# A change to a kernel

A Trainium2 kernel in raw Bass. Each change is traced through the code before it is run; then its result is given, and at the end why.

## The inputs

From the reference program:

~~~python
kernel_name = 'mk_conv_seq_d1_conv_nchw256_r4_8e952e'
~~~

The reference program's inputs, by name, type and shape:

~~~text
x: float32 [32, 64, 16, 16]
L0_conv_dw0_w: float32 [64, 1, 3, 3]
L0_conv_dw0_s: float32 [64]
L0_conv_dw0_b: float32 [64]
L0_conv_f0_w1: float32 [128, 64, 1, 1]
L0_conv_f0_s1: float32 [128]
L0_conv_f0_b1: float32 [128]
L0_conv_f0_w2: float32 [64, 128, 1, 1]
L0_conv_f0_s2: float32 [64]
L0_conv_f0_b2: float32 [64]
L0_conv_wq: float32 [64, 64]
L0_conv_wkv: float32 [128, 64]
L0_conv_pos: float32 [1, 49, 64]
L0_conv_scale_p: float32 [1, 1, 64]
L0_conv_dwc_w: float32 [16, 1, 5, 5]
L0_conv_dwc_b: float32 [16]
L0_conv_proj_w: float32 [64, 64]
L0_conv_proj_b: float32 [64]
L0_conv_dw1_w: float32 [64, 1, 3, 3]
L0_conv_dw1_s: float32 [64]
L0_conv_dw1_b: float32 [64]
L0_conv_f1_w1: float32 [128, 64, 1, 1]
L0_conv_f1_s1: float32 [128]
L0_conv_f1_b1: float32 [128]
L0_conv_f1_w2: float32 [64, 128, 1, 1]
L0_conv_f1_s2: float32 [64]
L0_conv_f1_b2: float32 [64]
~~~

## The kernel

This version passes the check below.

~~~python
from contextlib import ExitStack
import numpy as np
import concourse.bass as bass
from concourse import mybir
F32 = mybir.dt.float32
ALU = mybir.AluOpType
ACT = mybir.ActivationFunctionType
AX_X = mybir.AxisListType.X
B, C, HW, HID = 32, 64, 16, 128
NH, HD, WR = 4, 16, 7
PX = HW * HW
NG = 8
GP = 2
GC = GP * PX
TOK = WR * HW
NT = 5
TC = 2 * C
PITCH = HW + 1
PROWS = 2 * HW + 1
PADDED = 3 + (PROWS + 2) * PITCH
EPS = 1e-6
CONSTS = [("ident", 128), ("mask_band", 128), ("mask_bot", 128), ("bot_sel", 64), ("head_mask", 64),
          ("win_band", 3), ("win_bot", 6), ("pos_sel", 256), ("pad_sel", 256), ("s1", WR * 35)]
WEIGHTS = [("dw0w", 9), ("dw0s", 1), ("dw0b", 1), ("dw1w", 9), ("dw1s", 1), ("dw1b", 1),
           ("f0b1", 1), ("f0s1", 1), ("f0b2", 1), ("f0s2", 1), ("f1b1", 1), ("f1s1", 1), ("f1b2", 1), ("f1s2", 1),
           ("scale", 1), ("dwcb", 1), ("projb", 1), ("dwcw", 16), ("pos", 64),
           ("w1_0", 128), ("w1_1", 128), ("w2_0", 128), ("w2_1", 128), ("wqk", 128), ("wv", 128), ("proj", 128)]
def columns(table):
    at, out = 0, {}
    for name, n in table:
        out[name] = (at, at + n)
        at += n
    return out, at
CCOL, CTOT = columns(CONSTS)
WCOL, WTOT = columns(WEIGHTS)
def shape_constants():
    c = np.zeros((128, CTOT), np.float32)
    def put(name):
        a, b = CCOL[name]
        return c[:, a:b]
    put("ident")[:] = np.eye(128)
    tok = np.arange(128)
    band_ok = tok < TOK
    wx = np.minimum(tok % HW // WR, 2)
    n_band = tok // HW * WR + tok % HW - WR * wx
    pair, low = tok // 64, tok % 64
    bot_ok = low >= 32
    n_bot = (low // HW - 2) * WR + tok % HW - WR * wx
    same = wx[:, None] == wx[None]
    put("mask_band")[:] = same & band_ok[:, None] & band_ok[None]
    put("mask_bot")[:] = same & bot_ok[:, None] & bot_ok[None] & (pair[:, None] == pair[None])
    real = np.flatnonzero(bot_ok)
    put("bot_sel")[real, np.arange(64)] = 1
    put("head_mask")[:] = (tok[:, None] % C // HD) == (np.arange(C)[None] % NH)
    put("win_band")[:] = (wx[:, None] == np.arange(3)[None]) & band_ok[:, None]
    for j in range(2):
        put("win_bot")[:, 3 * j:3 * j + 3] = (wx[:, None] == np.arange(3)[None]) & (bot_ok & (pair == j))[:, None]
    for k, (n_of, ok) in enumerate([(n_band, band_ok), (n_bot, bot_ok)]):
        for p in np.flatnonzero(ok):
            put("pos_sel")[n_of[p], 128 * k + p] = 1
            for n in range(WR * WR):
                if (wx[p] == 2 and n % WR >= 2) or (k == 1 and n // WR >= 2):
                    put("pad_sel")[n, 128 * k + p] = 1
    s1 = put("s1").reshape(128, WR, 35)
    for dy in range(5):
        for dx in range(5):
            for y_out in range(WR):
                y_in = y_out + dy - 2
                if 0 <= y_in < WR:
                    s1[dy * 5 + dx, y_out, y_in * 5 + dx] = 1
    s2 = np.zeros((35, HW, TOK), np.float32)
    for y in range(WR):
        for dx in range(5):
            for x_out in range(HW):
                x_in = x_out + dx - 2
                if 0 <= x_in < HW and min(x_in // WR, 2) == min(x_out // WR, 2):
                    s2[y * 5 + dx, x_out, y * HW + x_in] = 1
    return c, s2.reshape(35, HW * TOK)
class Count:
    def __init__(self, sem):
        self.sem, self.n = sem, 0
    def mark(self, ins):
        ins.then_inc(self.sem, 1)
        self.n += 1
        return self.n
def window_block_kernel(nc, x, weights, consts, s2_in, out):
    PE_TAPS = [[0, 2], [0, 2, 6]]
    TAPS = [[t for t in range(9) if t not in PE_TAPS[s]] for s in range(2)]
    x_v = x.rearrange("(g j a) c h w -> g (a c) j (h w)", j=GP, a=2)
    out_v = out.rearrange("(g j a) c h w -> g (a c) j (h w)", j=GP, a=2)
    with ExitStack() as ctx:
        def sb(name, *shape):
            return ctx.enter_context(nc.sbuf_tensor(name, list(shape), F32))
        def sem(name):
            return ctx.enter_context(nc.semaphore(name))
        ps = ctx.enter_context(nc.psum_tensor("ps", [128, 8 * 512], F32))
        def bank(k, n=1):
            return ps[:, 512 * k:512 * (k + n)]
        P_DW, P_H, P_QK, P_V = 0, 1, 3, 6
        cst = sb("cst", 128, CTOT)
        wts = sb("wts", 128, WTOT)
        s2 = sb("s2", 35, HW * TOK)
        def cc(name, p=128):
            a, b = CCOL[name]
            return cst[0:p, a:b]
        def ww(name, p=128):
            a, b = WCOL[name]
            return wts[0:p, a:b]
        ident = cc("ident")
        xin = sb("xin", 128, NG, GC)
        xp = sb("xp", 128, 2, PADDED)
        acc = sb("acc", 128, 2, PROWS * HW)
        x1 = sb("x1", 128, 2, GC)
        hid = sb("hid", 128, 2, 2, GC)
        x2 = sb("x2", 128, NG, GC)
        dwf = sb("dwf", 128, 2, 9)
        diag = sb("diag", 128, 5, 128)
        w1s = sb("w1s", 128, 2, 128)
        w2s = sb("w2s", 64, 2, 128)
        w1t = sb("w1t", 128, 2, 2, 128)
        w2t = sb("w2t", 128, 2, C)
        wqks = sb("wqks", 128, 128)
        wqk = sb("wqk_bd", 128, 4, C)
        wv = sb("wv_bd", 128, 2, C)
        projt = sb("projt", 128, 2, C)
        projc = sb("projc", 128, 1)
        sp = sb("sp", 128, 12)
        inv = sb("inv", 128, 1)
        dinv = sb("dinv", 64, 64)
        ones = sb("ones", 64, 128)
        bc = sb("bc", 128, C)
        etile = sb("etile", 128, 2, C)
        pose = sb("pose", 128, NT, 2, C)
        kpad = sb("kpad", 49, 6, C)
        kpn = sb("kpn", 49, 4)
        padrhs = sb("padrhs", 49, 8, C)
        tqk = sb("tqk", 128, 2, NT, 2 * TC)
        kraw = sb("kraw", 128, NT, TC)
        sq = sb("sq", 128, NT, 2 * TC)
        t3 = sb("t3", 128, 2, NT, 2 * TC)
        s6 = sb("s6", 128, NT, 2 * TC)
        nrm = sb("nrm", 128, 4, 20)
        foc = sb("foc", 128, 2, 20)
        kf = sb("kf", 128, NT, TC)
        vband = sb("vband", 128, NG, 8, C)
        vbot = sb("vbot", 128, NG, 2, C)
        vmb = sb("vmb", 128, 3, 8, C)
        vmt = sb("vmt", 128, 6, 2, C)
        kv = sb("kv", 128, 18, C)
        prod = sb("prod", 128, NT, TC)
        den = sb("den", 128, 5, 40)
        q2 = sb("q2", 128, NT, TC)
        qt = sb("qt", 128, GP, PX)
        y = sb("y", 128, NG, GC)
        rrow = sb("rrow", 35, WR, HD)
        tband = sb("tband", TOK, HD, TOK)
        tbot = sb("tbot", 128, HD, 64)
        fmband = sb("fmband", TOK, NG * 8, C)
        fmbot = kv[0:64, 0:NG * 2, :]
        w_in, c_in, s2_arrived = sem("w_in"), sem("c_in"), sem("s2_arrived")
        x_in = [sem(f"x_in{g}") for g in range(NG)]
        zeroed = sem("zeroed")
        xp_ready, dw_ps, x1_ready = sem("xp_ready"), sem("dw_ps"), sem("x1_ready")
        h_ps, h_ready, f_ps, res_ready = sem("h_ps"), sem("h_ready"), sem("f_ps"), sem("res_ready")
        qk_ps, v_ps, tq_ready, kraw_ready, tk_ready = sem("qk_ps"), sem("v_ps"), sem("tq_ready"), sem("kraw_ready"), sem("tk_ready")
        krelu_ready = sem("krelu_ready")
        sq_ready, t3_ready, s6_ready = sem("sq_ready"), sem("t3_ready"), sem("s6_ready")
        ratio_ready, foc_ready, kf_ready = sem("ratio_ready"), sem("foc_ready"), sem("kf_ready")
        v_ready, vm_ready = sem("v_ready"), sem("vm_ready")
        kv_ps, kv_ready, ks_ps, prod_ready, q2_ready = sem("kv_ps"), sem("kv_ready"), sem("ks_ps"), sem("prod_ready"), sem("q2_ready")
        qt_ps, qt_ready, y_ps, y_ready = sem("qt_ps"), sem("qt_ready"), sem("y_ps"), sem("y_ready")
        fm_ps, fm_act, fm_dve = sem("fm_ps"), sem("fm_act"), sem("fm_dve")
        tp_ps, ysum_ready, pj_ps = sem("tp_ps"), sem("ysum_ready"), sem("pj_ps")
        stored = sem("stored")
        act_set, pe_set, dve_set = sem("act_set"), sem("pe_set"), sem("dve_set")
        dve_step = sem("dve_step")
        NFM = 10
        block = ctx.enter_context(nc.Block())
        def padded(m):
            v = xp[:, m % 2, 1 + PITCH:1 + PITCH + GP * (HW + 1) * PITCH]
            return v.rearrange("p (j h w) -> p j h w", j=GP, w=PITCH)[:, :, 0:HW, 0:HW]
        def tap_rows(m, tap):
            dy, dx = tap // 3 - 1, tap % 3 - 1
            at = 1 + (1 + dy) * PITCH + dx
            return xp[:, m % 2, at:at + PROWS * PITCH].rearrange("p (r w) -> p r w", w=PITCH)[:, :, 0:HW]
        def fm_chunk(c):
            if c < 8:
                src = ps[0:TOK, 512 * c:512 * c + 512].rearrange("p (d s h) -> p s d h", d=2, h=NH)
                dst = fmband[:, :, 8 * c:8 * c + 8].rearrange("p s (d h) -> p s d h", h=NH)
            else:
                src = ps[0:64, 512 * (c - 8):512 * (c - 8) + 512].rearrange("p (d s h) -> p s d h", d=8, h=NH)
                dst = fmbot[:, :, 32 * (c - 8):32 * (c - 8) + 32].rearrange("p s (d h) -> p s d h", h=NH)
            return src, dst
        def take_fm(eng, c):
            eng.wait_ge(fm_ps, c + 1)
            src, dst = fm_chunk(c)
            if c % 2:
                eng.activation(dst, src, ACT.Copy).then_inc(fm_act, 1)
            else:
                eng.tensor_copy(dst, src).then_inc(fm_dve, 1)
        def shifted(m, tap):
            dy, dx = tap // 3 - 1, tap % 3 - 1
            at = 1 + (1 + dy) * PITCH + dx
            full = xp[:, m % 2, :]
            return bass.AP(full.tensor, full.offset + at, [list(full.ap[0]), [(HW + 1) * PITCH, GP], [PITCH, HW], [1, HW]])
        @block.sync
        def _(eng):
            eng.dma_start(wts[:, :], weights).then_inc(w_in, 16)
            for g in range(NG):
                eng.dma_start(xin[:, g, :].rearrange("p (j n) -> p j n", j=GP), x_v[g]).then_inc(x_in[g], 16)
            for g in range(NG):
                eng.wait_ge(res_ready, NG + g + 1)
                eng.dma_start(out_v[g], xin[:, g, :].rearrange("p (j n) -> p j n", j=GP)).then_inc(stored, 16)
            eng.wait_ge(stored, 16 * NG)
        @block.gpsimd
        def _(eng):
            eng.memset(xp[:, :, :], 0.0).then_inc(zeroed, 1)
            eng.memset(w1t[:, :, :, :], 0.0).then_inc(zeroed, 1)
            eng.memset(wqk[:, :, :], 0.0).then_inc(zeroed, 1)
            eng.memset(wv[:, :, :], 0.0).then_inc(zeroed, 1)
            eng.memset(projt[:, :, :], 0.0).then_inc(zeroed, 1)
            eng.memset(ones[:, :], 1.0).then_inc(zeroed, 1)
            eng.memset(tbot[:, :, :], 0.0).then_inc(zeroed, 1)
            eng.wait_ge(c_in, 16)
            eng.wait_ge(dve_set, 8)
            for g in range(NG):
                eng.wait_ge(krelu_ready, g + 1)
                if g >= 2:
                    eng.wait_ge(t3_ready, g - 1)
                    eng.wait_ge(sq_ready, g - 1)
                eng.tensor_tensor(tqk[:, g % 2, :, TC:2 * TC].rearrange("p t (a c) -> p t a c", a=2),
                                  kraw[:, :, :].rearrange("p t (a c) -> p t a c", a=2),
                                  etile[:, :, :].unsqueeze(1).broadcast_to([128, NT, 2, C]), ALU.add).then_inc(tk_ready, 1)
                eng.wait_ge(v_ready, 2 * (g + 1))
                if g >= 1:
                    eng.wait_ge(kv_ps, g)
                for w in range(3):
                    eng.tensor_scalar(vmb[:, w, :, :], vband[:, g, :, :], cc("win_band")[:, w:w + 1], 0.0,
                                      ALU.mult, ALU.add)
                for w in range(6):
                    last = eng.tensor_scalar(vmt[:, w, :, :], vbot[:, g, :, :], cc("win_bot")[:, w:w + 1], 0.0,
                                             ALU.mult, ALU.add)
                last.then_inc(vm_ready, 1)
                eng.wait_ge(sq_ready, g + 1)
                eng.wait_ge(tk_ready, g + 1)
                if g >= 2:
                    eng.wait_ge(q2_ready, g - 1)
                eng.tensor_tensor(t3[:, g % 2, :, :], sq[:, :, :], tqk[:, g % 2, :, :], ALU.mult).then_inc(t3_ready, 1)
        @block.scalar
        def _(eng):
            eng.dma_start(cst[:, :], consts).then_inc(c_in, 16)
            eng.dma_start(s2[:, :], s2_in).then_inc(s2_arrived, 16)
            eng.wait_ge(dve_set, 1)
            eng.activation(sp[:, 1:2], sp[:, 0:1], ACT.Exp, scale=-1.0).then_inc(act_set, 1)
            eng.wait_ge(dve_set, 2)
            eng.activation(sp[:, 3:4], sp[:, 2:3], ACT.Ln).then_inc(act_set, 1)
            eng.wait_ge(dve_set, 10)
            eng.activation(kpn[:, 2:3], kpn[:, 3:4], ACT.Sqrt).then_inc(act_set, 1)
            def pad(g):
                eng.wait_ge(x_in[g], 16)
                if g == 0:
                    eng.wait_ge(zeroed, 1)
                if g >= 2:
                    eng.wait_ge(x1_ready, g - 1)
                    eng.wait_ge(dw_ps, g - 1)
                eng.activation(padded(g), xin[:, g, :].rearrange("p (j h w) -> p j h w", j=GP, h=HW),
                               ACT.Copy).then_inc(xp_ready, 1)
            def hidden(m):
                s = m // NG
                for a in range(2):
                    eng.wait_ge(h_ps, 2 * m + a + 1)
                    if m >= 2 and a == 0:
                        eng.wait_ge(f_ps, m - 1)
                    eng.activation(hid[:, m % 2, a, :], bank(P_H + a), ACT.Relu,
                                   bias=ww(f"f{s}b1")).then_inc(h_ready, 1)
            def take_v(g):
                eng.wait_ge(v_ps, g + 1)
                eng.activation(vband[:, g, :, :], ps[:, 512 * P_V:512 * P_V + 512].rearrange("p (s c) -> p s c", c=C),
                               ACT.Copy).then_inc(v_ready, 1)
                eng.activation(vbot[:, g, :, :], ps[:, 512 * P_V + 512:512 * P_V + 640].rearrange("p (s c) -> p s c", c=C),
                               ACT.Copy).then_inc(v_ready, 1)
            def relu_k(g):
                eng.wait_ge(kraw_ready, g + 1)
                eng.activation(kraw[:, :, :], kraw[:, :, :], ACT.Relu).then_inc(krelu_ready, 1)
            def squares(g):
                eng.wait_ge(tq_ready, g + 1)
                eng.wait_ge(tk_ready, g + 1)
                if g >= 1:
                    eng.wait_ge(t3_ready, g)
                    eng.wait_ge(ratio_ready, g)
                eng.activation(sq[:, :, :], tqk[:, g % 2, :, :], ACT.Square).then_inc(sq_ready, 1)
            def sixth(g):
                eng.wait_ge(t3_ready, g + 1)
                eng.activation(s6[:, :, :], t3[:, g % 2, :, :], ACT.Square).then_inc(s6_ready, 1)
            def ratio(g):
                eng.wait_ge(ratio_ready, g + 1)
                eng.activation(foc[:, g % 2, :], nrm[:, 3, :], ACT.Sqrt).then_inc(foc_ready, 1)
            def take_qt(g):
                eng.wait_ge(qt_ps, g + 1)
                eng.activation(qt[:, :, :], bank(P_V).rearrange("p (j n) -> p j n", j=GP), ACT.Copy).then_inc(qt_ready, 1)
            def take_y(g):
                eng.wait_ge(y_ps, g + 1)
                eng.activation(y[:, g, :], bank(P_V + 1), ACT.Copy).then_inc(y_ready, 1)
            pad(0)
            for n in range(NG + 1):
                if n + 1 < NG:
                    pad(n + 1)
                g = n - 1
                if g >= 0:
                    take_v(g)
                    relu_k(g)
                    squares(g)
                if n < NG:
                    hidden(n)
                if g >= 0:
                    sixth(g)
                    ratio(g)
                    take_qt(g)
                    take_y(g)
            for c in range(1, NFM, 2):
                take_fm(eng, c)
            for g in range(NG):
                hidden(NG + g)
        @block.tensor
        def _(eng):
            st = Count(pe_set)
            eng.wait_ge(c_in, 16)
            eng.wait_ge(w_in, 16)
            eng.wait_ge(dve_set, 3)
            for s in range(2):
                last = eng.transpose(ps[:, 128 * s:128 * s + 128], w1s[:, s, :], ident)
            for s in range(2):
                last = eng.transpose(ps[:, 256 + 64 * s:320 + 64 * s], w2s[:, s, :], cc("ident", 64)[:, 0:64])
            st.mark(last)
            eng.transpose(ps[:, 512:576], ww("wv", 64), cc("ident", 64)[:, 0:64])
            st.mark(eng.transpose(ps[:, 576:640], ww("proj", 64), cc("ident", 64)[:, 0:64]))
            eng.wait_ge(dve_set, 4)
            st.mark(eng.matmul(ps[:, 1024:1025], projt[:, :, :].rearrange("p a c -> p (a c)"), ww("dwcb"),
                               start=True, stop=True))
            eng.wait_ge(dve_set, 5)
            eng.transpose(ps[:, 1536:1664], wqks[:, :], ident)
            eng.wait_ge(zeroed, 6)
            st.mark(eng.matmul(ps[:, 2048:2112], ones[:, :], dinv[:, :], start=True, stop=True))
            for y_out in range(WR):
                last = eng.matmul(ps[0:35, 2560 + HD * y_out:2576 + HD * y_out],
                                  cc("s1", 25)[:, 35 * y_out:35 * y_out + 35], ww("dwcw", 25), start=True, stop=True)
            st.mark(last)
            eng.wait_ge(dve_set, 6)
            for k in range(2):
                last = eng.matmul(ps[:, 3072 + 64 * k:3136 + 64 * k], cc("pos_sel", 49)[:, 128 * k:128 * k + 128],
                                  kpad[:, 0, :], start=True, stop=True)
            st.mark(last)
            eng.wait_ge(s2_arrived, 16)
            eng.wait_ge(dve_set, 7)
            for x_out in range(HW):
                o = 512 * (x_out // 4) + 112 * (x_out % 4)
                last = eng.matmul(ps[0:TOK, o:o + 112], s2[:, TOK * x_out:TOK * x_out + TOK],
                                  rrow[:, :, :].rearrange("p y d -> p (y d)"), start=True, stop=True)
            st.mark(last)
            eng.wait_ge(dve_set, 12)
            def conv(m):
                s, g = divmod(m, NG)
                eng.wait_ge(xp_ready, m + 1)
                if m >= 1:
                    eng.wait_ge(res_ready, m)
                taps = PE_TAPS[s]
                for i, tap in enumerate(taps):
                    last = eng.matmul(bank(P_DW), diag[:, 2 * s + i, :], shifted(m, tap), start=(i == 0), stop=(i == len(taps) - 1))
                last.then_inc(dw_ps, 1)
            def ffn1(m):
                s = m // NG
                eng.wait_ge(x1_ready, m + 1)
                if m >= 1:
                    eng.wait_ge(h_ready, 2 * m)
                for a in range(2):
                    eng.matmul(bank(P_H + a), w1t[:, s, a, :], x1[:, m % 2, :], start=True, stop=True).then_inc(h_ps, 1)
            def ffn2(m):
                s = m // NG
                for a in range(2):
                    eng.wait_ge(h_ready, 2 * m + a + 1)
                    last = eng.matmul(ps[64 * a:64 * a + 64, 0:512], w2t[:, s, :], hid[:, m % 2, a, :], start=True, stop=True)
                last.then_inc(f_ps, 1)
            def by_token(g, o, w, n):
                for t in range(4):
                    at = PX * (t % 2) + TOK * (t // 2)
                    eng.matmul(ps[:, o + n * t:o + n * t + n], x2[:, g, at:at + 128], w, start=True, stop=True)
                for j in range(GP):
                    at = PX * j + PX - 64
                    last = eng.matmul(ps[64 * j:64 * j + 64, o + 4 * n:o + 5 * n], x2[:, g, at:at + 64], w,
                                      start=True, stop=True)
                return last
            def project_qk(g):
                eng.wait_ge(res_ready, g + 1)
                if g >= 1:
                    eng.wait_ge(kv_ready, g)
                by_token(g, 512 * P_QK, wqk[:, :, :].rearrange("p s c -> p (s c)"), 2 * TC).then_inc(qk_ps, 1)
            def project_v(g):
                if g >= 1:
                    eng.wait_ge(y_ready, g)
                by_token(g, 512 * P_V, wv[:, :, :].rearrange("p s c -> p (s c)"), TC).then_inc(v_ps, 1)
            def key_value(g):
                eng.wait_ge(kf_ready, g + 1)
                eng.wait_ge(vm_ready, g + 1)
                for t in range(4):
                    b, j = divmod(t, 2)
                    for a in range(2):
                        o = 512 * (P_QK + j) + 192 * b
                        eng.matmul(ps[64 * a:64 * a + 64, o:o + 192], kf[:, t, 64 * a:64 * a + 64],
                                   vmb[:, :, 2 * t + a, :], start=True, stop=True)
                for a in range(2):
                    o = 512 * (P_QK + 2)
                    last = eng.matmul(ps[64 * a:64 * a + 64, o:o + 384], kf[:, 4, 64 * a:64 * a + 64],
                                      vmt[:, :, a, :], start=True, stop=True)
                last.then_inc(kv_ps, 1)
            def key_sum(g):
                eng.wait_ge(v_ready, 2 * (g + 1))
                o = 512 * P_V
                eng.matmul(ps[:, o:o + 512], cc("mask_band"), kf[:, 0:4, :].rearrange("p t c -> p (t c)"), start=True, stop=False)
                eng.matmul(ps[:, o:o + 512], cc("pad_sel", 49)[:, 0:128], padrhs[:, :, :].rearrange("p s c -> p (s c)"),
                           start=False, stop=True)
                eng.matmul(ps[:, o + 512:o + 640], cc("mask_bot"), kf[:, 4, :], start=True, stop=False)
                eng.matmul(ps[:, o + 512:o + 640], cc("pad_sel", 49)[:, 128:256],
                           padrhs[:, 0:2, :].rearrange("p s c -> p (s c)"), start=False, stop=True).then_inc(ks_ps, 1)
            def turn_q(g):
                eng.wait_ge(q2_ready, g + 1)
                v = bank(P_V).rearrange("p (j n) -> p j n", j=GP)
                for t in range(4):
                    b, j = divmod(t, 2)
                    eng.transpose(v[:, j, TOK * b:TOK * b + TOK], q2[0:TOK, t, :], cc("ident", TOK)[:, 0:TOK])
                eng.matmul(v[:, :, PX - 32:PX], q2[:, 4, :], cc("bot_sel"), start=True, stop=True).then_inc(qt_ps, 1)
            def attend(g):
                eng.wait_ge(kv_ready, g + 1)
                eng.wait_ge(qt_ready, g + 1)
                for j in range(GP):
                    for wy in range(3):
                        for wx in range(3):
                            slot = 8 * 0 + (6 * j + 3 * wy + wx if wy < 2 else 12 + 3 * j + wx)
                            ry, rx = slice(WR * wy, min(WR * wy + WR, HW)), slice(WR * wx, min(WR * wx + WR, HW))
                            for a in range(2):
                                p = slice(64 * a, 64 * a + 64)
                                src = qt[p, j, :].rearrange("p (h w) -> p h w", w=HW)[:, ry, rx]
                                dst = ps[p, 512 * (P_V + 1) + PX * j:512 * (P_V + 1) + PX * j + PX]
                                dst = dst.rearrange("p (h w) -> p h w", w=HW)[:, ry, rx]
                                last = eng.matmul(dst, kv[p, slot, :], src, start=True, stop=True)
                last.then_inc(y_ps, 1)
            for n in range(NG + 1):
                g = n - 1
                if n < NG:
                    conv(n)
                if g >= 0:
                    project_v(g)
                    project_qk(g)
                if n < NG:
                    ffn1(n)
                    ffn2(n)
                if g >= 0:
                    key_value(g)
                    key_sum(g)
                    turn_q(g)
                    attend(g)
            eng.wait_ge(y_ready, NG)
            for c in range(8):
                for d in range(2):
                    dc = 2 * c + d
                    last = eng.matmul(ps[0:TOK, 512 * c + 256 * d:512 * c + 256 * d + 256], tband[:, dc, :],
                                      vband[0:TOK, :, :, NH * dc:NH * dc + NH].rearrange("p g s h -> p (g s) h"),
                                      start=True, stop=True)
                last.then_inc(fm_ps, 1)
            for c in range(2):
                eng.wait_ge((fm_dve, fm_act)[c], 1)
                for d in range(8):
                    dc = 8 * c + d
                    last = eng.matmul(ps[0:64, 512 * c + 64 * d:512 * c + 64 * d + 64], tbot[:, dc, :],
                                      vbot[:, :, :, NH * dc:NH * dc + NH].rearrange("p g s h -> p (g s) h"),
                                      start=True, stop=True)
                last.then_inc(fm_ps, 1)
            def turn_fm(g):
                eng.wait_ge(fm_dve, NFM // 2)
                eng.wait_ge(fm_act, NFM // 2)
                if g >= 2:
                    eng.wait_ge(ysum_ready, g - 1)
                v = bank(3 + g % 2).rearrange("p (j n) -> p j n", j=GP)
                for t in range(4):
                    b, j = divmod(t, 2)
                    s = 8 * g + 2 * t
                    eng.transpose(v[:, j, TOK * b:TOK * b + TOK], fmband[:, s:s + 2, :].rearrange("p s c -> p (s c)"),
                                  cc("ident", TOK)[:, 0:TOK])
                eng.transpose(v[:, :, PX - 32:PX], fmbot[:, 2 * g:2 * g + 2, :].rearrange("p s c -> p (s c)"),
                              cc("ident", 64)[:, 0:64]).then_inc(tp_ps, 1)
            def project(g):
                eng.wait_ge(ysum_ready, g + 1)
                if g >= 2:
                    eng.wait_ge(xp_ready, NG + g - 1)
                eng.matmul(bank(5 + g % 2), projt[:, :, :].rearrange("p a c -> p (a c)"), y[:, g, :],
                           start=True, stop=True).then_inc(pj_ps, 1)
            turn_fm(0)
            project(0)
            for g in range(NG):
                if g + 1 < NG:
                    turn_fm(g + 1)
                conv(NG + g)
                if g + 1 < NG:
                    project(g + 1)
                ffn1(NG + g)
                ffn2(NG + g)
        @block.vector
        def _(eng):
            st, step = Count(dve_set), Count(dve_step)
            def link(ins):
                eng.wait_ge(dve_step, step.mark(ins))
            eng.wait_ge(w_in, 16)
            link(eng.tensor_scalar(sp[:, 4:5], ww("scale"), -1.0, None, ALU.mult))
            st.mark(eng.tensor_tensor(sp[:, 0:1], ww("scale"), sp[:, 4:5], ALU.max))
            for s in range(2):
                link(eng.tensor_scalar(dwf[:, s, :], ww(f"dw{s}w"), ww(f"dw{s}s"), None, ALU.mult))
                link(eng.tensor_scalar(dwf[:, s, 4:5], dwf[:, s, 4:5], 1.0, None, ALU.add))
                eng.tensor_scalar(w1s[:, s, :], ww(f"w1_{s}"), ww(f"f{s}s1"), None, ALU.mult)
                last = eng.tensor_scalar(w2s[:, s, :], ww(f"w2_{s}", 64), ww(f"f{s}s2", 64), None, ALU.mult)
            link(last)
            eng.wait_ge(act_set, 1)
            st.mark(eng.tensor_scalar(sp[:, 2:3], sp[:, 1:2], 1.0, None, ALU.add))
            eng.wait_ge(dve_set, 2)
            st.mark(eng.tensor_scalar(sp[:, 5:6], sp[:, 2:3], 1.0, None, ALU.subtract))
            eng.wait_ge(dve_set, 3)
            link(eng.tensor_scalar(sp[:, 6:7], sp[:, 5:6], 0.0, None, ALU.is_equal))
            link(eng.tensor_tensor(sp[:, 5:6], sp[:, 5:6], sp[:, 6:7], ALU.add))
            link(eng.reciprocal(sp[:, 5:6], sp[:, 5:6]))
            link(eng.tensor_tensor(sp[:, 5:6], sp[:, 5:6], sp[:, 1:2], ALU.mult))
            eng.wait_ge(act_set, 2)
            link(eng.tensor_tensor(sp[:, 6:7], sp[:, 3:4], sp[:, 6:7], ALU.add))
            link(eng.tensor_tensor(sp[:, 6:7], sp[:, 6:7], sp[:, 5:6], ALU.mult))
            link(eng.scalar_tensor_tensor(sp[:, 7:8], ww("scale"), 0.0, sp[:, 6:7], ALU.max, ALU.add))
            link(eng.reciprocal(inv[:, :], sp[:, 7:8]))
            eng.wait_ge(pe_set, 2)
            eng.wait_ge(zeroed, 7)
            for a in range(2):
                p = slice(64 * a, 64 * a + 64)
                for s in range(2):
                    eng.tensor_copy(w1t[p, s, a, :], ps[p, 128 * s:128 * s + 128])
                eng.tensor_copy(wv[p, a, :], ps[p, 512:576])
                eng.tensor_copy(projt[p, a, :], ps[p, 576:640])
            st.mark(eng.tensor_copy(w2t[:, :, :], ps[:, 256:384].rearrange("p (s c) -> p s c", s=2)))
            eng.tensor_scalar(wqks[:, :], ww("wqk"), inv[:, 0:1], None, ALU.mult)
            st.mark(eng.tensor_scalar(dinv[:, :], cc("ident", 64)[:, 0:64], inv[0:64, 0:1], None, ALU.mult))
            eng.wait_ge(pe_set, 4)
            eng.tensor_tensor(projc[:, :], ps[:, 1024:1025], ww("projb"), ALU.add)
            for a in range(2):
                p = slice(64 * a, 64 * a + 64)
                eng.tensor_copy(wqk[p, a:a + 3:2, :], ps[p, 1536:1664].rearrange("p (s c) -> p s c", s=2))
            link(eng.tensor_copy(bc[:, :], ps[:, 2048:2112]))
            st.mark(eng.tensor_tensor(kpad[:, 0, :], ww("pos", 49), bc[0:49, :], ALU.mult))
            eng.wait_ge(pe_set, 5)
            st.mark(eng.tensor_copy(rrow[:, :, :], ps[0:35, 2560:2560 + WR * HD].rearrange("p (y d) -> p y d", d=HD)))
            for a in range(2):
                last = eng.tensor_scalar(etile[:, a, :], bc[:, :], EPS, None, ALU.mult)
            st.mark(last)
            eng.wait_ge(dve_set, 8)
            link(eng.tensor_scalar(kpad[:, 1, :], ww("pos", 49), 0.0, EPS, ALU.max, ALU.add))
            st.mark(eng.tensor_tensor(kpad[:, 2, :], kpad[:, 1, :], bc[0:49, :], ALU.mult))
            eng.wait_ge(dve_set, 9)
            link(eng.tensor_tensor(kpad[:, 3, :], kpad[:, 2, :], kpad[:, 2, :], ALU.mult))
            link(eng.tensor_reduce(kpn[:, 0:1], kpad[:, 3, :], AX_X, ALU.add))
            link(eng.tensor_tensor(kpad[:, 4, :], kpad[:, 2, :], kpad[:, 3, :], ALU.mult))
            link(eng.tensor_tensor(kpad[:, 5, :], kpad[:, 4, :], kpad[:, 4, :], ALU.mult))
            link(eng.tensor_reduce(kpn[:, 1:2], kpad[:, 5, :], AX_X, ALU.add))
            link(eng.reciprocal(kpn[:, 1:2], kpn[:, 1:2]))
            st.mark(eng.tensor_tensor(kpn[:, 3:4], kpn[:, 0:1], kpn[:, 1:2], ALU.mult))
            eng.wait_ge(act_set, 3)
            for s in range(8):
                eng.tensor_scalar(padrhs[:, s, :], kpad[:, 4, :], kpn[:, 2:3], None, ALU.mult)
            eng.wait_ge(pe_set, 6)
            for t in range(NT):
                k = t // 4
                for a in range(2):
                    last = eng.tensor_copy(pose[:, t, a, :], ps[:, 3072 + 64 * k:3136 + 64 * k])
            for s in range(2):
                for i, tap in enumerate(PE_TAPS[s]):
                    last = eng.tensor_scalar(diag[:, 2 * s + i, :], ident, dwf[:, s, tap:tap + 1], None, ALU.mult)
            eng.wait_ge(pe_set, 7)
            for q in range(4):
                src = ps[0:TOK, 512 * q:512 * q + 448].rearrange("p (x y d) -> p d y x", x=4, y=WR)
                dst = tband[:, :, :].rearrange("p d (y x) -> p d y x", x=HW)[:, :, :, 4 * q:4 * q + 4]
                last = eng.tensor_copy(dst, src)
            st.mark(last)
            eng.wait_ge(dve_set, 11)
            eng.tensor_copy(tbot[32:64, :, 0:32], tband[0:32, :, 0:32])
            st.mark(eng.tensor_copy(tbot[96:128, :, 32:64], tband[0:32, :, 0:32]))
            def tap(m, i):
                s = m // NG
                k = TAPS[s][i]
                a = acc[:, m % 2, :].rearrange("p (r w) -> p r w", w=HW)
                w = dwf[:, s, k:k + 1]
                if i == 0:
                    eng.wait_ge(xp_ready, m + 1)
                    step.mark(eng.tensor_scalar(a, tap_rows(m, k), w, ww(f"dw{s}b"), ALU.mult, ALU.add))
                else:
                    eng.wait_ge(dve_step, step.last)
                    step.mark(eng.scalar_tensor_tensor(a, tap_rows(m, k), w, a, ALU.mult, ALU.add))
                step.last = step.n
            def combine(m):
                eng.wait_ge(dw_ps, m + 1)
                eng.wait_ge(dve_step, step.last)
                if m >= 2:
                    eng.wait_ge(h_ps, 2 * (m - 1))
                full = acc[:, m % 2, :]
                a = bass.AP(full.tensor, full.offset, [list(full.ap[0]), [(HW + 1) * HW, GP], [1, PX]])
                eng.tensor_tensor(x1[:, m % 2, :].rearrange("p (j n) -> p j n", j=GP),
                                  bank(P_DW).rearrange("p (j n) -> p j n", j=GP), a, ALU.add).then_inc(x1_ready, 1)
            def residual(m):
                s, g = divmod(m, NG)
                eng.wait_ge(f_ps, m + 1)
                eng.wait_ge(x1_ready, m + 1)
                dst = x2[:, g, :] if s == 0 else xin[:, g, :]
                eng.scalar_tensor_tensor(dst, bank(P_DW), ww(f"f{s}b2"), x1[:, m % 2, :], ALU.add, ALU.add)\
                   .then_inc(res_ready, 1)
            def q_t(g):
                eng.wait_ge(qk_ps, g + 1)
                if g >= 2:
                    eng.wait_ge(t3_ready, g - 1)
                src = ps[:, 512 * P_QK:512 * P_QK + 1280].rearrange("p (t n) -> p t n", t=NT)
                e = etile[:, :, :].rearrange("p a c -> p (a c)").unsqueeze(1).broadcast_to([128, NT, TC])
                eng.scalar_tensor_tensor(tqk[:, g % 2, :, 0:TC], src[:, :, 0:TC], 0.0, e, ALU.max, ALU.add)\
                   .then_inc(tq_ready, 1)
            def k_raw(g):
                if g >= 1:
                    eng.wait_ge(tk_ready, g)
                src = ps[:, 512 * P_QK:512 * P_QK + 1280].rearrange("p (t n) -> p t n", t=NT)
                eng.tensor_tensor(kraw[:, :, :], src[:, :, TC:2 * TC], pose[:, :, :, :].rearrange("p t a c -> p t (a c)"),
                                  ALU.add).then_inc(kraw_ready, 1)
            def norm2(g):
                eng.wait_ge(sq_ready, g + 1)
                step.mark(eng.tensor_reduce(nrm[:, 0, :], sq[:, :, :].rearrange("p t (s c) -> p (t s) c", c=C), AX_X, ALU.add))
            def norm6(g):
                eng.wait_ge(s6_ready, g + 1)
                link(eng.tensor_reduce(nrm[:, 1, :], s6[:, :, :].rearrange("p t (s c) -> p (t s) c", c=C), AX_X, ALU.add))
                link(eng.reciprocal(nrm[:, 2, :], nrm[:, 1, :]))
                eng.tensor_tensor(nrm[:, 3, :], nrm[:, 0, :], nrm[:, 2, :], ALU.mult).then_inc(ratio_ready, 1)
            def ratio_of(g, qk, n):
                f = foc[:, g % 2, :].rearrange("p (t s a) -> p t s a", s=2, a=2)[:, :, qk, :]
                return f.unsqueeze(3).broadcast_to([128, NT, 2, n])
            def k_focus(g):
                eng.wait_ge(foc_ready, g + 1)
                if g >= 1:
                    eng.wait_ge(ks_ps, g)
                eng.tensor_tensor(kf[:, :, :].rearrange("p t (a c) -> p t a c", a=2),
                                  t3[:, g % 2, :, TC:2 * TC].rearrange("p t (a c) -> p t a c", a=2),
                                  ratio_of(g, 1, C), ALU.mult).then_inc(kf_ready, 1)
            def take_kv(g):
                eng.wait_ge(kv_ps, g + 1)
                if g >= 1:
                    eng.wait_ge(y_ps, g)
                src = ps[:, 512 * P_QK:512 * P_QK + 1536].rearrange("p (k n) -> p k n", k=3)[:, :, 0:384]
                mask = cc("head_mask").unsqueeze(1).unsqueeze(1).broadcast_to([128, 3, 6, C])
                eng.tensor_tensor(kv[:, :, :].rearrange("p (k s) c -> p k s c", k=3),
                                  src.rearrange("p k (s c) -> p k s c", c=C), mask, ALU.mult).then_inc(kv_ready, 1)
            def q_scale(g):
                eng.wait_ge(ks_ps, g + 1)
                o = 512 * P_V
                link(eng.tensor_tensor(prod[:, :, :], ps[:, o:o + 640].rearrange("p (t n) -> p t n", t=NT),
                                       t3[:, g % 2, :, 0:TC], ALU.mult))
                link(eng.tensor_reduce(den[:, 0, :], prod[:, :, :].rearrange("p t (s c) -> p (t s) c", c=HD), AX_X, ALU.add))
                fq = ratio_of(g, 0, NH)
                def by_head(k):
                    return den[:, k, :].rearrange("p (t a h) -> p t a h", t=NT, a=2)
                link(eng.tensor_tensor(by_head(1), by_head(0), fq, ALU.mult))
                link(eng.tensor_scalar(den[:, 2, :], den[:, 1, :], EPS, None, ALU.add))
                link(eng.reciprocal(den[:, 3, :], den[:, 2, :]))
                link(eng.tensor_tensor(by_head(4), by_head(3), fq, ALU.mult))
                if g >= 1:
                    eng.wait_ge(qt_ps, g)
                r = den[:, 4, :].rearrange("p (t s) -> p t s", t=NT).unsqueeze(3).broadcast_to([128, NT, 8, HD])
                eng.tensor_tensor(q2[:, :, :].rearrange("p t (s c) -> p t s c", c=HD),
                                  t3[:, g % 2, :, 0:TC].rearrange("p t (s c) -> p t s c", c=HD), r, ALU.mult)\
                   .then_inc(q2_ready, 1)
            nt = len(TAPS[0])
            for n in range(NG + 1):
                g = n - 1
                if n < NG:
                    tap(n, 0)
                if g >= 0:
                    q_t(g)
                    k_raw(g)
                if n < NG:
                    for i in range(1, nt):
                        tap(n, i)
                    combine(n)
                if g >= 0:
                    norm2(g)
                    norm6(g)
                if n < NG:
                    residual(n)
                if g >= 0:
                    k_focus(g)
                    take_kv(g)
                    q_scale(g)
            for c in range(0, NFM, 2):
                take_fm(eng, c)
            def add_fm(g):
                eng.wait_ge(tp_ps, g + 1)
                eng.tensor_tensor(y[:, g, :], y[:, g, :], bank(3 + g % 2), ALU.add).then_inc(ysum_ready, 1)
            def attended(g):
                m = NG + g
                eng.wait_ge(pj_ps, g + 1)
                eng.wait_ge(dw_ps, m - 1)
                eng.wait_ge(x1_ready, m - 1)
                for j in range(GP):
                    last = eng.scalar_tensor_tensor(padded(m)[:, j], bank(5 + g % 2)[:, PX * j:PX * j + PX]
                                                    .rearrange("p (h w) -> p h w", w=HW), projc[:, 0:1],
                                                    x2[:, g, PX * j:PX * j + PX].rearrange("p (h w) -> p h w", w=HW),
                                                    ALU.add, ALU.add)
                last.then_inc(xp_ready, 1)
            add_fm(0)
            attended(0)
            for g in range(NG):
                if g + 1 < NG:
                    add_fm(g + 1)
                tap(NG + g, 0)
                if g + 1 < NG:
                    attended(g + 1)
                for i in range(1, len(TAPS[1])):
                    tap(NG + g, i)
                combine(NG + g)
                if g >= 1:
                    pass
                residual(NG + g)
def kernel(**inputs):
    import concourse.bacc as bacc
    from concourse.bass_utils import run_bass_kernel_spmd
    f = {k.replace("L0_conv_", ""): np.ascontiguousarray(v) for k, v in inputs.items()}
    dt = f["x"].dtype
    consts, s2 = shape_constants()
    order = np.arange(C).reshape(NH, HD).T.ravel()
    w = np.zeros((128, WTOT), dt)
    def put(name, value, times=1):
        a, b = WCOL[name]
        value = value.reshape(value.shape[0], -1)
        for k in range(times):
            n = value.shape[0]
            w[n * k:n * k + n, a:a + value.shape[1]] = value
        return w[:, a:b]
    def put_twice(name, value):
        a, b = WCOL[name]
        n = value.shape[1]
        w[0:value.shape[0], a:a + n] = value
        w[0:value.shape[0], a + n:b] = value
    for s in range(2):
        put(f"dw{s}w", f[f"dw{s}_w"].reshape(C, 9), 2)
        put(f"dw{s}s", f[f"dw{s}_s"], 2)
        put(f"dw{s}b", f[f"dw{s}_b"], 2)
        put(f"f{s}b1", f[f"f{s}_b1"])
        put(f"f{s}s1", f[f"f{s}_s1"])
        put(f"f{s}b2", f[f"f{s}_b2"], 2)
        put(f"f{s}s2", f[f"f{s}_s2"])
        put_twice(f"w1_{s}", f[f"f{s}_w1"].reshape(HID, C))
        put(f"w2_{s}", f[f"f{s}_w2"].reshape(C, HID))
    put("scale", f["scale_p"].reshape(C), 2)
    put("dwcb", np.concatenate([f["dwc_b"][order[i] % HD:order[i] % HD + 1] for i in range(C)]), 2)
    put("projb", f["proj_b"], 2)
    put("dwcw", f["dwc_w"].reshape(HD, 25).T)
    put("pos", f["pos"].reshape(WR * WR, C))
    put_twice("wqk", np.concatenate([f["wq"], f["wkv"][:C]]))
    put_twice("wv", f["wkv"][C:][order])
    put_twice("proj", f["proj_w"][:, order])
    nc = bacc.Bacc("TRN2", target_bir_lowering=False, num_devices=1)
    arrays = {"in_x": f["x"], "in_weights": w, "in_consts": consts, "in_s2": s2}
    aps = [nc.dram_tensor(n, a.shape, mybir.dt.from_np(a.dtype), kind="ExternalInput").ap() for n, a in arrays.items()]
    out = nc.dram_tensor("out", f["x"].shape, F32, kind="ExternalOutput").ap()
    window_block_kernel(nc, *aps, out)
    r = run_bass_kernel_spmd(nc, [arrays], core_ids=[0])
    return r.results[0]["out"]
~~~

## The check

Each version is built for the chip and then run in the instruction-level simulator with its race detector on. The run must end, and the outputs must be finite and agree with the reference within bounds. A version can fail by a data race, a semaphore race, a deadlock, NaN or inf, wrong values, a read of memory that it has not written, or a refusal by the build. The simulator fills memory that was never written with NaN and refuses most reads of bytes that still belong to an earlier tile.

## Change 1, to the kernel above

~~~diff
--- before.py
+++ after.py
@@ -231,6 +231,11 @@
                 eng.tensor_tensor(tqk[:, g % 2, :, TC:2 * TC].rearrange("p t (a c) -> p t a c", a=2),
                                   kraw[:, :, :].rearrange("p t (a c) -> p t a c", a=2),
                                   etile[:, :, :].unsqueeze(1).broadcast_to([128, NT, 2, C]), ALU.add).then_inc(tk_ready, 1)
+                eng.wait_ge(sq_ready, g + 1)
+                eng.wait_ge(tk_ready, g + 1)
+                if g >= 2:
+                    eng.wait_ge(q2_ready, g - 1)
+                eng.tensor_tensor(t3[:, g % 2, :, :], sq[:, :, :], tqk[:, g % 2, :, :], ALU.mult).then_inc(t3_ready, 1)
                 eng.wait_ge(v_ready, 2 * (g + 1))
                 if g >= 1:
                     eng.wait_ge(kv_ps, g)
@@ -241,11 +246,6 @@
                     last = eng.tensor_scalar(vmt[:, w, :, :], vbot[:, g, :, :], cc("win_bot")[:, w:w + 1], 0.0,
                                              ALU.mult, ALU.add)
                 last.then_inc(vm_ready, 1)
-                eng.wait_ge(sq_ready, g + 1)
-                eng.wait_ge(tk_ready, g + 1)
-                if g >= 2:
-                    eng.wait_ge(q2_ready, g - 1)
-                eng.tensor_tensor(t3[:, g % 2, :, :], sq[:, :, :], tqk[:, g % 2, :, :], ALU.mult).then_inc(t3_ready, 1)
         @block.scalar
         def _(eng):
             eng.dma_start(cst[:, :], consts).then_inc(c_in, 16)
@@ -302,21 +302,25 @@
                 eng.wait_ge(y_ps, g + 1)
                 eng.activation(y[:, g, :], bank(P_V + 1), ACT.Copy).then_inc(y_ready, 1)
             pad(0)
-            for n in range(NG + 1):
+            for n in range(NG + 3):
+                g1, g2, g3 = n - 1, n - 2, n - 3
+                if 0 <= g3:
+                    take_y(g3)
+                if 0 <= g1 < NG:
+                    take_v(g1)
+                    relu_k(g1)
                 if n + 1 < NG:
                     pad(n + 1)
-                g = n - 1
-                if g >= 0:
-                    take_v(g)
-                    relu_k(g)
-                    squares(g)
+                if 0 <= g1 < NG:
+                    squares(g1)
                 if n < NG:
                     hidden(n)
-                if g >= 0:
-                    sixth(g)
-                    ratio(g)
-                    take_qt(g)
-                    take_y(g)
+                if 0 <= g1 < NG:
+                    sixth(g1)
+                if 0 <= g2 < NG:
+                    take_qt(g2)
+                if 0 <= g1 < NG:
+                    ratio(g1)
             for c in range(1, NFM, 2):
                 take_fm(eng, c)
             for g in range(NG):
@@ -391,16 +395,20 @@
                 return last
             def project_qk(g):
                 eng.wait_ge(res_ready, g + 1)
-                if g >= 1:
-                    eng.wait_ge(kv_ready, g)
+                if g >= 2:
+                    eng.wait_ge(kv_ready, g - 1)
                 by_token(g, 512 * P_QK, wqk[:, :, :].rearrange("p s c -> p (s c)"), 2 * TC).then_inc(qk_ps, 1)
             def project_v(g):
-                if g >= 1:
-                    eng.wait_ge(y_ready, g)
+                if g >= 2:
+                    eng.wait_ge(y_ready, g - 1)
+                    eng.wait_ge(qt_ready, g - 1)
                 by_token(g, 512 * P_V, wv[:, :, :].rearrange("p s c -> p (s c)"), TC).then_inc(v_ps, 1)
             def key_value(g):
                 eng.wait_ge(kf_ready, g + 1)
                 eng.wait_ge(vm_ready, g + 1)
+                if g + 1 < NG:
+                    eng.wait_ge(kraw_ready, g + 2)
+                    eng.wait_ge(tq_ready, g + 2)
                 for t in range(4):
                     b, j = divmod(t, 2)
                     for a in range(2):
@@ -413,7 +421,7 @@
                                       vmt[:, :, a, :], start=True, stop=True)
                 last.then_inc(kv_ps, 1)
             def key_sum(g):
-                eng.wait_ge(v_ready, 2 * (g + 1))
+                eng.wait_ge(v_ready, 2 * min(g + 2, NG))
                 o = 512 * P_V
                 eng.matmul(ps[:, o:o + 512], cc("mask_band"), kf[:, 0:4, :].rearrange("p t c -> p (t c)"), start=True, stop=False)
                 eng.matmul(ps[:, o:o + 512], cc("pad_sel", 49)[:, 0:128], padrhs[:, :, :].rearrange("p s c -> p (s c)"),
@@ -443,21 +451,24 @@
                                 dst = dst.rearrange("p (h w) -> p h w", w=HW)[:, ry, rx]
                                 last = eng.matmul(dst, kv[p, slot, :], src, start=True, stop=True)
                 last.then_inc(y_ps, 1)
-            for n in range(NG + 1):
-                g = n - 1
+            for n in range(NG + 3):
+                g1, g2, g3 = n - 1, n - 2, n - 3
+                if 0 <= g1 < NG:
+                    project_qk(g1)
+                if 0 <= g3:
+                    attend(g3)
                 if n < NG:
                     conv(n)
-                if g >= 0:
-                    project_v(g)
-                    project_qk(g)
+                if 0 <= g1 < NG:
+                    project_v(g1)
+                if 0 <= g2 < NG:
+                    key_value(g2)
+                    key_sum(g2)
                 if n < NG:
                     ffn1(n)
                     ffn2(n)
-                if g >= 0:
-                    key_value(g)
-                    key_sum(g)
-                    turn_q(g)
-                    attend(g)
+                if 0 <= g2 < NG:
+                    turn_q(g2)
             eng.wait_ge(y_ready, NG)
             for c in range(8):
                 for d in range(2):
@@ -622,6 +633,7 @@
                 eng.scalar_tensor_tensor(tqk[:, g % 2, :, 0:TC], src[:, :, 0:TC], 0.0, e, ALU.max, ALU.add)\
                    .then_inc(tq_ready, 1)
             def k_raw(g):
+                eng.wait_ge(qk_ps, g + 1)
                 if g >= 1:
                     eng.wait_ge(tk_ready, g)
                 src = ps[:, 512 * P_QK:512 * P_QK + 1280].rearrange("p (t n) -> p t n", t=NT)
@@ -665,34 +677,40 @@
                 link(eng.tensor_tensor(by_head(1), by_head(0), fq, ALU.mult))
                 link(eng.tensor_scalar(den[:, 2, :], den[:, 1, :], EPS, None, ALU.add))
                 link(eng.reciprocal(den[:, 3, :], den[:, 2, :]))
-                link(eng.tensor_tensor(by_head(4), by_head(3), fq, ALU.mult))
+                step.mark(eng.tensor_tensor(by_head(4), by_head(3), fq, ALU.mult))
+                step.den = step.n
+            def q_final(g):
+                eng.wait_ge(dve_step, step.den)
                 if g >= 1:
                     eng.wait_ge(qt_ps, g)
                 r = den[:, 4, :].rearrange("p (t s) -> p t s", t=NT).unsqueeze(3).broadcast_to([128, NT, 8, HD])
                 eng.tensor_tensor(q2[:, :, :].rearrange("p t (s c) -> p t s c", c=HD),
                                   t3[:, g % 2, :, 0:TC].rearrange("p t (s c) -> p t s c", c=HD), r, ALU.mult)\
                    .then_inc(q2_ready, 1)
-            nt = len(TAPS[0])
-            for n in range(NG + 1):
-                g = n - 1
+            for n in range(NG + 2):
+                g1, g2 = n - 1, n - 2
                 if n < NG:
-                    tap(n, 0)
-                if g >= 0:
-                    q_t(g)
-                    k_raw(g)
+                    for i in range(3):
+                        tap(n, i)
+                if 0 <= g1 < NG:
+                    k_raw(g1)
+                    q_t(g1)
                 if n < NG:
-                    for i in range(1, nt):
+                    for i in range(3, len(TAPS[0])):
                         tap(n, i)
                     combine(n)
-                if g >= 0:
-                    norm2(g)
-                    norm6(g)
+                if 0 <= g1 < NG:
+                    norm2(g1)
+                if 0 <= g2:
+                    take_kv(g2)
+                    q_scale(g2)
                 if n < NG:
                     residual(n)
-                if g >= 0:
-                    k_focus(g)
-                    take_kv(g)
-                    q_scale(g)
+                if 0 <= g2:
+                    q_final(g2)
+                if 0 <= g1 < NG:
+                    norm6(g1)
+                    k_focus(g1)
             for c in range(0, NFM, 2):
                 take_fm(eng, c)
             def add_fm(g):
~~~

### Trace

1. Hunks in order.
- Pool: t3(g), with its sq_ready, tk_ready and q2_ready waits, moves ahead of the v_ready/kv_ps waits and the vmb/vmt writes.
- ACT: the loop has NG+3 trips, ordered take_y(n-3), take_v and relu_k(n-1), pad(n+1), squares(n-1), hidden(n), sixth(n-1), take_qt(n-2), ratio(n-1).
- PE project_qk (banks 3-5): waits kv_ready g-1 instead of g. project_v (banks 6, 7): waits y_ready g-1 and qt_ready g-1, from g=2 on.
- PE key_value: adds waits kraw_ready g+2 and tq_ready g+2. key_sum: waits v_ready 2*min(g+2, NG).
- PE loop, NG+3 trips: project_qk(n-1), attend(n-3), conv(n), project_v(n-1), key_value and key_sum(n-2), ffn1 and ffn2(n), turn_q(n-2).
- DVE k_raw: adds the qk_ps wait and now precedes q_t.
- DVE q_scale is split; q_final waits dve_step at step.den. The loop has NG+2 trips: taps 0-2, k_raw, q_t, remaining taps, combine, norm2(n-1), take_kv and q_scale(n-2), residual(n), q_final(n-2), norm6 and k_focus(n-1).

2. Can the new Pool order deadlock? Pool trip g needs krelu_ready g+1, sq_ready g+1 and q2_ready g-1 (q_final(g-2), one DVE trip earlier). squares(g) needs tk_ready g+1, already issued, plus t3_ready g and ratio_ready g from the previous trip. vmb(g) then waits kv_ps g, which is key_value(g-1), run by PE at n=g+1. Its inputs are kf_ready g and vm_ready g from earlier trips, plus kraw_ready g+1 and tq_ready g+1 from the same DVE trip. No cycle appears.

3. Main cycle check at n=4 (g1=3, g2=2, g3=1). PE project_qk(3) needs res_ready 4 (residual(3), DVE n=3) and kv_ready 2. attend(1) needs kv_ready 2 and qt_ready 2, both produced at n=3. conv(4) needs pad(4), done at ACT n=3. project_v(3) needs y_ready 2, from take_y(1), first on ACT at n=4. key_sum(2) needs v_ready 8, from take_v(3), next on ACT. ffn2(4) needs hidden(4), which follows squares(3), fed by Pool. DVE residual(4) needs f_ps 5. q_final(2) needs qt_ps 2 from n=3. turn_q(2) then goes, take_qt(2) follows, norm6(3) has s6 from sixth(3), and ratio(3) follows. Every wait points to earlier work, so this trip closes.

4. Are shared SBUF buffers safe?
- t3[g%2]: t3(3) waits q2_ready 2, so q_final(1) has read; k_focus(1) precedes it on DVE.
- foc[g%2]: ratio(3) waits ratio_ready 4, after q_scale(1) on DVE.
- nrm row 0: norm2 only marks, but norm6's first link waits for the whole dve_step count, which includes it.
- den row 4: q_final waits step.den, set by q_scale in the same trip, `eng.wait_ge(dve_step, step.den)`.
- kf: k_focus(3) waits ks_ps 3, key_sum(2), after key_value(2) on PE.
- kv: take_kv(2) waits y_ps 2, so attend(1) has read.
- qt: take_qt(2) waits qt_ps 3, which follows attend(1) on PE, whose matmuls complete in program order per the Trainium skill's TensorE page.
- vmb: single copy, guarded by kv_ps g.

5. Banks 3-5. project_qk(g) overwrites key_value(g-2)'s result. take_kv(g-2) makes kv_ready g-1, exactly the wait. key_value(g) then overwrites project_qk(g+1)'s result, and needs kraw_ready g+2 and tq_ready g+2, so both DVE readers are done. At n=9 there is no project_qk(8), so does key_value(7) meet take_kv(6)? attend(6) in front of it waits kv_ready 7, which closes it.

6. Banks 6 and 7, early trips. project_v(1) at n=2 has no wait of its own, and take_v(0) must have read. project_qk(1) in front waits res_ready 2, from residual(1), from ffn2(1), from hidden(1), which follows take_v(0) on ACT's strict FIFO. So take_v(0) comes first.

7. Middle trip n=4. attend(1) writes bank 7; take_y(1) reads it. project_v(3) waits `eng.wait_ge(y_ready, g - 1)` = 2, so take_y(1) is done before bank 7 is rewritten, and key_sum(2) behind it on PE inherits the protection. qt_ready 2 covers take_qt(1) in bank 6. In key_sum(2), v_ready 8 covers both reads by take_v(3).

8. Drain trip n=9 (g1=8, g2=7, g3=6). project_v is guarded by `0 <= g1 < NG`, so it is skipped, and its y_ready wait goes with it. PE runs attend(6), writing bank 7 and raising y_ps to 7, then key_value(7), then key_sum(7). key_sum(7) writes `ps[:, o + 512:o + 640]`, which is bank 7 columns 0-127. ACT at n=9 starts take_y(6): it waits y_ps 7 and reads `bank(P_V + 1)`, all of bank 7. Does anything make key_sum(7) wait for that read?
- key_sum(7): v_ready 2*min(9, 8) = 16, met by take_v(7) at ACT n=8, before take_y(6).
- key_value(7): kf_ready 8 from k_focus(7), DVE n=8, fed by ratio(7), last on ACT at n=8, still before take_y(6). vm_ready 8 depends on v_ready 16 and kv_ps 7. The kraw/tq waits are skipped, since g+1 = NG.
- attend(6): kv_ready 7 and qt_ready 7, both from n=8.
- conv, ffn1 and ffn2 do not run at n=9.
No wait on y_ready 7 or on any later ACT work lies between. The read by take_y(6) and the write by key_sum(7) share partitions, columns and bank and are unordered. The Trainium skill's PSUM page says engines touching one bank and quadrant together collide, and asks for a semaphore guard by bank.

9. How soon could they meet? key_value(7) and the band matmuls separate them in time, so the copy may usually finish first and the numbers could be right. That separation is duration, not order. A detector that works from ordering reports the pair.

10. Last trips otherwise. turn_q(7) writes bank 6 after q2_ready 8. attend(7) at n=10 waits qt_ready 8, from take_qt(7), which follows take_y(6) on ACT. take_y(7) exists at ACT n=10, so y_ready reaches 8 and the fm phase starts. fmbot's alias of kv is written only after fm_ps, which follows attend(7) on PE.

11. Semaphore targets: each changed wait is on a counter raised by one engine, in order. The two new key_value targets reach at most 8, and g=7 skips them. No ambiguity or unreachable target appears.

12. Weighing: no deadlock, unwritten read or illegal operand was found. One fault stands: in the drain, key_sum(7) rewrites bank 7 while take_y(6) may still be reading it, because the only y_ready guard sat in the skipped project_v. The forecast is a PSUM data race, with some chance that the time gap hides it.

Verdict before the run: it fails with a data race (chance of passing: 14 in 100).

### Result

The version failed with a data race.

~~~text
PsumBankConflict: PSUM bank conflict (core 0): PE WRITE(ps) and the earlier Activation READ(ps) both use PSUM bank 7, partitions 0-31, and nothing orders them: the earlier instruction is Activation instruction #91 and engine PE is only synchronized with Activation instructions through #90.
Prior Instruction I-448 : ACT Activation wait:S[y_ps]>=7 out=[dt.float32@y_set+3072:[[4096, 128], [1, 512]]] in=[dt.float32@ps_set+3584:[[4096, 128], [1, 512]], 0, 1, 0] func=ActivationFunctionType.Copy  update:S[y_ready]++1
Current Instruction I-1221 :  PE Matmult out=[dt.float32@ps_set+3584:[[4096, 128], [1, 128]]] in=[dt.float32@kf_set+512:[[640, 128], [1, 128]], dt.float32@cst_set+256:[[1278, 128], [1, 128]]] start_tensor_calc=True stop_tensor_calc=False tile_size=(128, 128) tile_position=(0, 0) 
~~~

## Trying a fix

Step 8 found this fault. Activation instruction #91 (I-448) is `take_y(6)`, with y_ps>=7; I-1221 is `key_sum(7)` writing columns 0-127 of bank 7. PE reaches only Activation #90. `key_sum` needs its own `y_ready` wait, because `project_v` is absent from the drain.

~~~diff
--- before.py
+++ after.py
@@ -423,4 +423,6 @@
             def key_sum(g):
                 eng.wait_ge(v_ready, 2 * min(g + 2, NG))
+                if g >= 1:
+                    eng.wait_ge(y_ready, g)
                 o = 512 * P_V
                 eng.matmul(ps[:, o:o + 512], cc("mask_band"), kf[:, 0:4, :].rearrange("p t c -> p (t c)"), start=True, stop=False)
~~~

For g = 7 the wait asks for `y_ready` 7, which `take_y(6)` raises before PE rewrites bank 7. Its input `attend(6)` is already issued, so no cycle forms. For g from 1 to 6, `project_v(g + 1)` has already waited for the same count. Bank 6 is covered by `qt_ready` 7 in `attend(6)`, and banks 3-5 by `kv_ready` 7. The remaining risk is a fault that the stop at this one hid, in the last two trips or the second stage. Chance of passing: 93 in 100.

The patched version passed the check.

The run confirms that the `y_ready` wait closes the pair and that no further fault appears under the check; the patched version was not run on a chip. The patch cures the fault. It gives up only the overlap of `key_sum(7)` with `take_y(6)`, and no part of the change is undone.

## Why change 1 failed

The deciding rule is the checker's: two engines that use one PSUM bank in the same 32-partition quadrant need an order between them, and the time spent in the work between them is not one. Before the change, `project_v(7)` waited for y_ready 7 ahead of `key_sum(7)` in the same trip, and PE's program order carried that wait on to the write.

A chip can be harmed too: the Trainium skill's PSUM page reports that a TensorE write overlapping in time with a ScalarE read of the same bank and quadrant raises `PSUM_COLLISION` and mostly spoils the read. Whether they overlap there was not run.

The trace in hindsight. The forecast was right. Step 8 decided it, by running trip n=9 and noticing that the skipped `project_v` took its y_ready wait along. Step 12 left some chance that the time gap would hide the fault; the result bears out step 9, that a detector which works from ordering reports the pair. Whether the copy would finish first on a chip stays open.

To carry over. When a software pipeline is deepened and its drain trips skip a stage, list the waits inside the skipped stage and check whether a later stage on the same engine was relying on them for a shared PSUM bank or any other shared buffer.
